# A change to a kernel

A Trainium2 kernel in Tile for eight cores. Each change is traced through the code before it is run; then its result is given, and at the end why.

## The reference

~~~python
import numpy as np
import jax
import jax.numpy as jnp
def _softmax(x, axis=-1):
    return jax.nn.softmax(x, axis=axis)
def _gelu(x):
    return jax.nn.gelu(x, approximate=True)
def _silu(x):
    return jax.nn.silu(x)
def _sigmoid(x):
    return jax.nn.sigmoid(x)
def _layernorm(x, axis=-1, eps=1e-05):
    m = jnp.mean(x, axis=axis, keepdims=True)
    v = jnp.var(x, axis=axis, keepdims=True)
    return (x - m) / jnp.sqrt(v + eps)
def _scatter_add(tgt, idx, src, axis=0):
    return tgt.at[idx].add(src)
def _segment_sum(src, seg, n):
    return jax.ops.segment_sum(src, seg, n)
kernel_name = 'mk_metaformer_d1_conv_nchw512_r2_04bee0'
def setup_float32(seed: int=0):
    np.random.seed(seed)
    _w = jnp.asarray
    def _rec_inputs():
        import jax
        import jax.numpy as jnp
        _gk = jax.random.key(0)
        x = 1.508e-05 + 1 * jax.random.normal(jax.random.fold_in(_gk, 1), (8, 256, 64, 64), jnp.float32)
        return x
    x = _rec_inputs()
    def _L0_conv_setup():
        import jax, jax.numpy as jnp
        import numpy as np
        CHANNELS = [256, 128, 64, 32]
        key = jax.random.key(0)
        x = jax.random.normal(key, (8, 256, 64, 64), dtype=jnp.float32)
        return {'x': x, 'ind': 0}
    _L0_conv_all = _L0_conv_setup()
    _L0_conv_in = {k: v for k, v in _L0_conv_all.items() if k in ()}
    del _L0_conv_all
    def _L0_ffn_setup():
        import jax, jax.numpy as jnp
        import numpy as np
        MARK_AX, OP_ADD, OP_SUB = (0, 1, 2)
        ALU_LO, ALU_HI = (16, 32)
        AX_CARRY_LO, AX_CARRY_HI = (48, 32)
        OPCODE_BASE = 40
        OUTPUT_LO, OUTPUT_HI, CARRY = (64, 72, 80)
        NIB_A, NIB_B, OP_START = (0, 1, 10)
        RESULT, CARRY_OUT = (50, 101)
        GE_POS, GE_DIM = (8, 80)
        OPC_ADD, OPC_SUB = (25, 26)
        B, S, D = (8, 2048, 256)
        def _decode_nibble(x, base):
            return jnp.argmax(x[..., base:base + 16] > 0.5, axis=-1).astype(x.dtype)
        def _pipeline(h, W, b):
            for i in range(3):
                h = jnp.einsum('bspd,od->bspo', h, W[i]) + b[i]
                if i < 2:
                    h = jax.nn.relu(h)
            return h
        key = jax.random.key(0)
        kx, k1, k2, k3, k4 = jax.random.split(key, 5)
        x_bd = jax.random.uniform(kx, (B, S, D), dtype=jnp.float32)
        Wa = jax.random.normal(k1, (3, GE_DIM, GE_DIM), dtype=jnp.float32) * 0.05
        ba = jax.random.normal(k2, (3, GE_DIM), dtype=jnp.float32) * 0.05
        Ws = jax.random.normal(k3, (3, GE_DIM, GE_DIM), dtype=jnp.float32) * 0.05
        bs = jax.random.normal(k4, (3, GE_DIM), dtype=jnp.float32) * 0.05
        return {'x_bd': x_bd, 'Wa': Wa, 'ba': ba, 'Ws': Ws, 'bs': bs}
    _L0_ffn_all = _L0_ffn_setup()
    _L0_ffn_in = {k: v for k, v in _L0_ffn_all.items() if k in ('Wa', 'ba', 'Ws', 'bs')}
    del _L0_ffn_all
    return {'x': x, 'L0_ffn_Wa': _L0_ffn_in['Wa'], 'L0_ffn_ba': _L0_ffn_in['ba'], 'L0_ffn_Ws': _L0_ffn_in['Ws'], 'L0_ffn_bs': _L0_ffn_in['bs']}
def reference_float32(x, L0_ffn_Wa, L0_ffn_ba, L0_ffn_Ws, L0_ffn_bs):
    import jax
    import jax.numpy as jnp
    def _L0_conv_ref(x, ind):
        import jax, jax.numpy as jnp
        import numpy as np
        CHANNELS = [256, 128, 64, 32]
        C = CHANNELS[ind]
        assert x.shape[1] == C
        kernel = jnp.full((C, 1, 3, 3), 1.0 / 9.0, dtype=x.dtype)
        out = jax.lax.conv_general_dilated(x, kernel, window_strides=(1, 1), padding=((1, 1), (1, 1)), feature_group_count=C, dimension_numbers=('NCHW', 'OIHW', 'NCHW'))
        return out
    def _L0_ffn_ref(x_bd, Wa, ba, Ws, bs):
        import jax, jax.numpy as jnp
        import numpy as np
        MARK_AX, OP_ADD, OP_SUB = (0, 1, 2)
        ALU_LO, ALU_HI = (16, 32)
        AX_CARRY_LO, AX_CARRY_HI = (48, 32)
        OPCODE_BASE = 40
        OUTPUT_LO, OUTPUT_HI, CARRY = (64, 72, 80)
        NIB_A, NIB_B, OP_START = (0, 1, 10)
        RESULT, CARRY_OUT = (50, 101)
        GE_POS, GE_DIM = (8, 80)
        OPC_ADD, OPC_SUB = (25, 26)
        B, S, D = (8, 2048, 256)
        def _decode_nibble(x, base):
            return jnp.argmax(x[..., base:base + 16] > 0.5, axis=-1).astype(x.dtype)
        def _pipeline(h, W, b):
            for i in range(3):
                h = jnp.einsum('bspd,od->bspo', h, W[i]) + b[i]
                if i < 2:
                    h = jax.nn.relu(h)
            return h
        x = x_bd
        Bsz, seq, _ = x.shape
        x_ge = jnp.zeros((Bsz, seq, GE_POS, GE_DIM), dtype=x.dtype)
        x_ge = x_ge.at[..., 0, NIB_A].set(_decode_nibble(x, ALU_LO))
        x_ge = x_ge.at[..., 1, NIB_A].set(_decode_nibble(x, ALU_HI))
        x_ge = x_ge.at[..., 0, NIB_B].set(_decode_nibble(x, AX_CARRY_LO))
        x_ge = x_ge.at[..., 1, NIB_B].set(_decode_nibble(x, AX_CARRY_HI))
        x_ge = x_ge.at[..., :, OP_START + OPC_ADD].set(x[..., OPCODE_BASE + OPC_ADD][..., None])
        x_ge = x_ge.at[..., :, OP_START + OPC_SUB].set(x[..., OPCODE_BASE + OPC_SUB][..., None])
        mark = x[..., MARK_AX] > 0.5
        m_add = mark & (x[..., OP_ADD] > 0.5)
        m_sub = mark & ~(x[..., OP_ADD] > 0.5) & (x[..., OP_SUB] > 0.5)
        active = (m_add | m_sub).astype(x.dtype)
        y_add = _pipeline(x_ge, Wa, ba)
        y_sub = _pipeline(x_ge, Ws, bs)
        y = jnp.where(m_add[..., None, None], y_add, jnp.where(m_sub[..., None, None], y_sub, x_ge))
        res_lo = jnp.clip(jnp.round(y[..., 0, RESULT]), 0, 15).astype(jnp.int32)
        res_hi = jnp.clip(jnp.round(y[..., 1, RESULT]), 0, 15).astype(jnp.int32)
        oh_lo = jax.nn.one_hot(res_lo, 16, dtype=x.dtype) * active[..., None]
        oh_hi = jax.nn.one_hot(res_hi, 16, dtype=x.dtype) * active[..., None]
        carry = (jnp.round(y[..., 1, CARRY_OUT]) > 0.5).astype(x.dtype) * active
        out = x
        out = out.at[..., OUTPUT_LO:OUTPUT_LO + 16].add(2.0 * oh_lo)
        out = out.at[..., OUTPUT_HI:OUTPUT_HI + 16].add(2.0 * oh_hi)
        out = out.at[..., CARRY].add(carry)
        return out
    def _gn(v, G=32, eps=1e-05):
        B_, C_, H_, W_ = v.shape
        g = v.reshape(B_, G, C_ // G, H_, W_)
        m = jnp.mean(g, axis=(2, 3, 4), keepdims=True)
        s = jnp.var(g, axis=(2, 3, 4), keepdims=True)
        return ((g - m) / jnp.sqrt(s + eps)).reshape(v.shape)
    def _ln_c(v, eps=1e-06):
        m = jnp.mean(v, axis=1, keepdims=True)
        s = jnp.var(v, axis=1, keepdims=True)
        return (v - m) / jnp.sqrt(s + eps)
    def _ln_t(v, eps=1e-05):
        m = jnp.mean(v, axis=-1, keepdims=True)
        s = jnp.var(v, axis=-1, keepdims=True)
        return (v - m) / jnp.sqrt(s + eps)
    def _to_tokens(v):
        B_, C_, H_, W_ = v.shape
        return v.reshape(B_, C_, H_ * W_).transpose(0, 2, 1)
    def _from_tokens(t, like):
        B_, C_, H_, W_ = like.shape
        return t.transpose(0, 2, 1).reshape(B_, C_, H_, W_)
    x = x + _L0_conv_ref(_ln_c(x), 0)
    t = _to_tokens(x)
    t = t + _L0_ffn_ref(_ln_t(t), L0_ffn_Wa, L0_ffn_ba, L0_ffn_Ws, L0_ffn_bs)
    x = _from_tokens(t, x)
    return x
_drawn_inputs = setup_float32
def setup_float32(seed=0):
    import zlib
    import numpy as np
    out = dict(_drawn_inputs(seed))
    spreads = {}
    factors = {}
    for name, (base, spread) in spreads.items():
        noise = np.random.default_rng([zlib.crc32(name.encode()), seed]).standard_normal(out[name].shape)
        drawn = base * np.exp(spread * noise) if base else spread * noise
        out[name] = jnp.asarray(drawn.astype(out[name].dtype))
    for name, factor in factors.items():
        out[name] = (out[name] * factor).astype(out[name].dtype)
    return out
def setup_inputs():
    return {k: jnp.asarray(v).astype(jnp.bfloat16) for k, v in setup_float32(0).items()}
def reference(**inputs):
    out = reference_float32(**{k: v.astype(jnp.float32) for k, v in inputs.items()})
    return jax.tree.map(lambda v: v.astype(jnp.bfloat16), out)
~~~

## The kernel

This version passes the check below.

~~~python
import numpy as np
import ml_dtypes
from concourse import mybir, bass
from concourse.libnrt import PhysicalAddress, get_dma_mask_from_physical, logical_to_physical_core_id
F32 = mybir.dt.float32
BF = mybir.dt.bfloat16
ACTF = mybir.ActivationFunctionType
OP = mybir.AluOpType
LOADS = [0, 2, 4, 8, 16, 32]
UNITS = [(0, 1), (1, 2)] + [(a, a + 2) for a in range(2, 32, 2)]
CHUNKS = [0, 2] + list(range(4, 33, 4))
DECODE = [(0, 8, "Pool"), (8, 16, "Pool"), (16, 24, "Pool"), (24, 32, "DVE")]
FFN_AFTER = {8: [("d", 0)], 16: [("d", 1), ("g", 0)], 18: [("g", 1), ("p", 0)], 22: [("g", 2)], 24: [("d", 2), ("g", 3), ("p", 1)],
             26: [("g", 4)], 30: [("d", 3), ("g", 5), ("p", 2), ("g", 6), ("g", 7), ("p", 3)]}
PIECES = [(0, 8), (8, 16), (16, 24), (24, 32)]
NB = 7
XN = 12
AHEAD = 0.05
EARLY = 0.5
LEAD = 21
LAT = {("PE", "PE"): 0.0, ("PE", "ACT"): 0.2, ("PE", "DVE"): 0.2, ("ACT", "ACT"): 0.03, ("Pool", "Pool"): 0.105, ("ACT", "Pool"): 0.1}
MAGIC = 12582912.0
def input_shard_spec():
    return {"x": (("core_a", "core_b", "hbm"), None, None, None)}
def _tables():
    p = np.arange(128)
    row, col = p // 64, p % 64
    near = np.abs(col[:, None] - col[None, :]) <= 1
    b_self = near
    b_prev = near & (row[:, None] == 1) & (row[None, :] == 0)
    b_next = near & (row[:, None] == 0) & (row[None, :] == 1)
    ident = np.eye(128)
    nib = np.broadcast_to((16 - np.arange(16))[None, :], (128, 16))
    idx = np.broadcast_to(np.arange(1, 17)[None, :], (128, 16))
    return np.concatenate([b_self, b_prev, b_next, ident, nib, idx], axis=1).astype(ml_dtypes.bfloat16)
def _rows():
    r = np.zeros((1, 789))
    for n in range(2):
        for pos in range(2):
            for k in range(4):
                r[0, (2 * n + pos) * 128 + 32 * k + 6 * n + 5] = 1.0
        r[0, 512 + 34 + 80 + 81 * n] = 1.0
    return r.astype(ml_dtypes.bfloat16)
class Planner:
    def __init__(self):
        self.ops = []
        self.banks = {}
    def add(self, eng, dur, deps, fn, prio, acq=None):
        engs = eng if isinstance(eng, tuple) else (eng,)
        durs = dur if isinstance(dur, tuple) else (dur,) * len(engs)
        self.ops.append(dict(e=dict(zip(engs, durs)), deps=[d for d in deps if d is not None], fn=fn, prio=prio, acq=acq))
        return len(self.ops) - 1
    def users(self, bank_op, ops):
        self.banks.setdefault(bank_op, set()).update(ops)
    def run(self):
        n = len(self.ops)
        end, where = [None] * n, [None] * n
        free = {}
        left = list(range(n))
        order = []
        slots = [0.0] * NB
        n_t = n_f = 0
        held = {}
        t_left = sum(o["acq"] == "T" for o in self.ops)
        of_bank = {}
        for b, us in self.banks.items():
            for u in us:
                of_bank.setdefault(u, []).append(b)
        waiting = {b: set(us) for b, us in self.banks.items()}
        def slot(kind, wanted):
            if not slots or (kind == "T" and wanted and n_t >= NB - 1) or (kind == "F" and t_left and n_f):
                return None
            return min(slots)
        wanted = False
        while left:
            cand = {}
            for i in left:
                o = self.ops[i]
                if any(end[d] is None for d in o["deps"]):
                    continue
                base = 0.0
                if o["acq"]:
                    wanted |= o["acq"] == "F"
                    base = slot(o["acq"], wanted)
                    if base is None:
                        continue
                for g, dur in o["e"].items():
                    r = base
                    for d in o["deps"]:
                        r = max(r, end[d] + LAT.get((where[d], g), 0.13))
                    cand.setdefault(g, []).append((max(r, free.get(g, 0.0)), o["prio"], i, dur))
            best = None
            for g, c in cand.items():
                t0 = min(c)[0]
                pick = min((q for q in c if q[0] <= t0 + (EARLY if q[1] < 25 else AHEAD)), key=lambda q: (q[1], q[0], q[2]))
                if best is None or pick[0] < best[0][0]:
                    best = (pick, g)
            (s, _, i, dur), g = best
            end[i], where[i] = s + dur, g
            if g != "DMA":
                free[g] = end[i]
            if self.ops[i]["acq"]:
                slots.remove(min(slots))
                held[i] = self.ops[i]["acq"]
                t_left -= held[i] == "T"
                n_t += held[i] == "T"
                n_f += held[i] == "F"
            for b in of_bank.get(i, ()):
                waiting[b].discard(i)
                if not waiting[b]:
                    slots.append(max(end[u] for u in self.banks[b]) + 0.15)
                    n_t -= held[b] == "T"
                    n_f -= held[b] == "F"
            order.append((s, len(order), i, g))
            left.remove(i)
        W=4.0
        for g in ("PE","ACT","DVE"):
            b={}
            for s, _, i, gg in order:
                if gg==g: b[int(s//W)]=b.get(int(s//W),0)+self.ops[i]["e"][g]
            print("PLAN",g,' '.join(f"{int(100*b.get(w,0)/W):3d}" for w in range(20)), sum(b.values()))
        for s, _, i, g in sorted(order):
            if self.ops[i]["fn"]:
                self.ops[i]["fn"](g)
        return max(end)
def kernel(tc, ins, outs):
    nc = tc.nc
    x, out = ins["x"], outs[0]
    xv = x[:, :, :, :].rearrange("b (h p) r c -> p h (b r c)", h=2)
    ov = out[:, :, :, :].rearrange("b k r c -> k b (r c)")
    weights = (ins["L0_ffn_Wa"], ins["L0_ffn_Ws"])
    biases = (ins["L0_ffn_ba"], ins["L0_ffn_bs"])
    tab_dram = nc.inline_tensor(_tables(), name="tables")
    row_dram = nc.inline_tensor(_rows(), name="rows")
    NCK = len(CHUNKS) - 1
    with tc.sbuf_pool(name="big", bufs=1) as big, tc.sbuf_pool(name="ring", bufs=3) as ring, \
            tc.psum_pool(name="ps", bufs=1) as ps:
        land = big.tile([128, 8, 8192], BF, name="land")
        landF = big.tile([128, 8, 1024], BF, name="landF")
        xs = big.tile([128, 2, 4096], BF, name="xs")
        xn = big.tile([128, 12, 256], BF, name="xn")
        tab = big.tile([128, 544], BF, name="tab")
        jc = big.tile([128, 2, 256], BF, name="jc")
        mcol = big.tile([128, 1], BF, name="mcol")
        bits = big.tile([128, 32, 64], BF, name="bits")
        s32 = big.tile([128, 32, 32], BF, name="s32")
        base = big.tile([128, 32, 6], BF, name="base")
        feat = big.tile([128, 8, 4, 32], BF, name="feat")
        m_sb = big.tile([128, 32], F32, name="m_sb")
        ssq = big.tile([128, 2, 32], F32, name="ssq")
        junk = [big.tile([128, 256], BF, name=f"junk{i}") for i in range(4)]
        pw = big.tile([80, 2, 2, 81], BF, name="pw")
        w2n = big.tile([81, 277], BF, name="w2n")
        bcol = big.tile([80, 2, 3], BF, name="bcol")
        apad = big.tile([81, 2, 2, 128], BF, name="apad")
        w1t = big.tile([128, 324], BF, name="w1t")
        wz = big.tile([128, 128], BF, name="wz")
        w1 = big.tile([128, 4, 324], BF, name="w1")
        w2 = big.tile([128, 4, 81], BF, name="w2")
        w3 = big.tile([81, 6], BF, name="w3")
        mk = big.tile([128, 2, 32], BF, name="mk")
        act = big.tile([128, 32], F32, name="act")
        ft = big.tile([128, 8, 128], BF, name="ft")
        h2s = [big.tile([81, 2, 512], BF, name=f"h2{i}") for i in range(3)]
        h1 = [big.tile([128, 3, 512], BF, name=f"h1{i}") for i in range(3)]
        bself, bprev, bnext = tab[:, 0:128], tab[:, 128:256], tab[:, 256:384]
        ident, nibw, idx16 = tab[:, 384:512], tab[:, 512:528], tab[:, 528:544]
        own = land[:, 0, :]
        banks, pair = {}, {}
        misc = ps.tile([128, 512], F32, name="misc")
        mps = misc[:, 0:32]
        yps = misc[:, 64:256].rearrange("p (t n k) -> p t n k", n=2, k=3)
        nc.vector.memset(wz[:], 0.0)
        nc.vector.memset(jc[:], -1.0 / 256)
        warm = wz[:].unsqueeze(1).to_broadcast([128, 4, 128])
        nc.vector.memset(mcol[:], 1.0 / 256)
        nc.vector.memset(apad[:], 0.0)
        nc.vector.memset(w2n[:], 0.0)
        nc.vector.memset(base[:, :, 5:6], 1.0)
        hot = ring.tile([128, 1], F32, name="hot")
        nc.scalar.activation(out=hot[:], in_=wz[:, 0:1], func=ACTF.Sqrt)
        def load(i):
            a, b = LOADS[i] * 128, LOADS[i + 1] * 128
            nc.sync.dma_start(out=xs[:, :, a:b], in_=xv[:, :, a:b])
        load(0)
        load(1)
        nc.sync.dma_start(out=tab[:], in_=tab_dram[:, :])
        for i in range(2, len(LOADS) - 2):
            load(i)
        for n in range(2):
            wv = weights[n][:, :, :].rearrange("l o d -> o l d")
            nc.sync.dma_start(out=pw[:, n, :, 0:80], in_=wv[:, 0:3:2, :])
            nc.sync.dma_start(out=w2n[0:80, 34 + 81 * n:114 + 81 * n], in_=wv[:, 1, :])
            nc.sync.dma_start(out=bcol[:, n, :], in_=biases[n][:, :].rearrange("l o -> o l"), allow_slow_non_contiguous=True)
        load(len(LOADS) - 2)
        nc.sync.dma_start(out=apad[80:81].rearrange("p n q c -> p (n q c)"), in_=row_dram[:, 0:512])
        nc.sync.dma_start(out=w2n[80:81, :], in_=row_dram[:, 512:789])
        for h, off in ((0, -160), (0, 96), (1, -32)):
            nc.gpsimd.affine_select(out=jc[:, h, :], in_=jc[:, h, :], pattern=[[1, 256]], compare_op=OP.not_equal,
                                    fill=255.0 / 256, base=off, channel_multiplier=-1)
        P = Planner()
        t_load, t = [], 2.6
        for i in range(len(LOADS) - 1):
            t += 0.2 * (LOADS[i + 1] - LOADS[i]) + (0.42 if i == 2 else 0.0)
            if i == len(LOADS) - 2:
                t_weights = P.add("DMA", t - 2.0, [], None, 0)
            t_load.append(P.add("DMA", t, [], None, 0))
        uses = [0]
        def take():
            uses[0] += 1
            return uses[0], []
        def bank(b):
            if b not in banks:
                banks[b] = ps.tile([128, 512], F32, name="T", bufs=NB)
            return banks[b][:]
        def px(t, n=1):
            v = bank(pair[t]).rearrange("p (a c) -> p a c", a=2)
            return v[:, t % 2 if t > 1 else 0, :] if n == 1 else v
        def bc(ap, n, m):
            return ap.unsqueeze(2).to_broadcast([128, n, m])
        def spans(a, b):
            m = (a // (XN) + 1) * XN
            return [(a, b)] if b <= m else [(a, m), (m, b)]
        def sl(a, b):
            return slice(a % (XN), a % (XN) + b - a)
        def warmup(_):
            for i in range(6):
                nc.tensor.matmul(misc[:], lhsT=wz[:], rhs=warm, start=True, stop=True, skip_group_check=True)
        P.add("PE", 2.5, [], warmup, -1)
        sends = []
        tin, xns, mcps, fins, convs, touts, evacs = {}, {}, {}, {}, [], [], []
        def stage_tin(a, b):
            k = take()[0]
            for t in range(a, b):
                pair[t] = k
            ld = t_load[[i for i in range(len(LOADS) - 1) if LOADS[i] <= b - 1][-1]]
            def f(_):
                for j in range(b - a):
                    c = (a + j) * 128
                    for h in range(2):
                        nc.tensor.matmul(px(a + j), lhsT=xs[:, h, c:c + 128], rhs=jc[:, h, :],
                                         start=(j == 0 and h == 0), stop=True, skip_group_check=True)
            c = P.add("PE", 0.25 * (b - a), [ld], f, 10 * a - LEAD, acq="T")
            for t in range(a, b):
                tin[t] = c
        nsq = [0]
        def square(k, t, deps, prio):
            def f(_):
                nsq[0] += 1
                nc.scalar.activation(out=junk[nsq[0] % 4][:], in_=px(t), func=ACTF.Square, accum_out=ssq[:, k, t:t + 1])
            return P.add("ACT", 0.36, deps, f, prio)
        small = {}
        def stage_a(a, b):
            n, pr = b - a, 10 * a - LEAD
            sq = [square(0, t, [tin[t]], pr) for t in range(a, b)]
            st = {}
            def fsq(_):
                st["s"] = ring.tile([128, 2, 4], F32, name="sa", bufs=6)
                nc.scalar.activation(out=st["s"][:, 0, 0:n], in_=ssq[:, 0, a:b], func=ACTF.Sqrt, scale=81.0 / 256, bias=81e-6)
            c = P.add("ACT", 0.1, sq, fsq, pr)
            c = P.add("DVE", 0.08, [c], lambda _: nc.vector.reciprocal(st["s"][:, 1, 0:n], st["s"][:, 0, 0:n]), pr)
            lo = a
            while lo < b:
                hi = min(b, lo // 2 * 2 + 2)
                prev = [convs[i] for i, (p, q) in enumerate(UNITS[:len(convs)]) if p - 1 < hi - XN and lo - XN < q + 1]
                def fx(_, lo=lo, hi=hi):
                    if hi - lo == 2:
                        nc.vector.tensor_tensor(xn[:, sl(lo, hi), :], px(lo, 2), bc(st["s"][:, 1, lo - a:hi - a], 2, 256), OP.mult)
                    else:
                        nc.vector.tensor_tensor(xn[:, lo % (XN), :], px(lo), st["s"][:, 1, lo - a:hi - a].to_broadcast([128, 256]), OP.mult)
                d = P.add("DVE", 0.07 + 0.267 * (hi - lo), [c] + prev, fx, pr)
                for t in range(lo, hi):
                    xns[t] = d
                lo = hi
        mlast = []
        def means(a, b, prio):
            ld = t_load[[i for i in range(len(LOADS) - 1) if LOADS[i] < b][-1]]
            def mm(_):
                for t in range(a, b):
                    for h in range(2):
                        nc.tensor.matmul(mps[:, t:t + 1], lhsT=xs[:, h, t * 128:t * 128 + 128], rhs=mcol[:],
                                         start=(h == 0), stop=(h == 1), skip_group_check=True)
            c = P.add("PE", 0.055 * (b - a), [ld] + mlast, mm, prio)
            mlast[:] = [P.add("DVE", 0.07, [c], lambda _: nc.vector.tensor_copy(m_sb[:, a:b], mps[:, a:b]), prio)]
            for t in range(a, b):
                mcps[t] = mlast[0]
        def slots(t0, t1):
            a, b = [q for q in PIECES if q[0] <= t0 < q[1]][0]
            v = s32[:, a:b, :].rearrange("p (i k) f -> p k i f", k=4)
            m = (b - a) // 4
            if (t0, t1) == (a, b):
                return v
            k, i = divmod(t0 - a, m)
            if t1 - t0 <= m:
                return v[:, k, i:i + t1 - t0, :]
            return v[:, k:k + (t1 - t0) // m, :, :]
        def S(t):
            return xs[:, :, t * 128:(t + 1) * 128]
        def stage_b(a, b):
            n, pr = b - a, 10 * a
            def conv(_):
                def mm(lo, hi, w, off):
                    for q0, q1 in spans(lo + off, hi + off):
                        o0 = q0 - off
                        o = px(o0, 2) if q1 - q0 == 2 else px(o0)
                        r = xn[:, sl(q0, q1), :] if q1 - q0 == 2 else xn[:, q0 % (XN), :]
                        nc.tensor.matmul(o, lhsT=w, rhs=r, start=False, stop=True, skip_group_check=True)
                mm(a, b, bself, 0)
                if max(a, 1) < b:
                    mm(max(a, 1), b, bprev, -1)
                mm(a, min(b, 31), bnext, 1)
            cvs = [P.add("PE", 0.35 * n, [xns[t] for t in range(max(a - 1, 0), min(b + 1, 32))], conv, pr)]
            convs.append(cvs[-1])
            sq = [square(1, t, cvs, pr) for t in range(a, b)]
            st = {}
            def fsq(_):
                st["s"] = ring.tile([128, 4, 2], F32, name="sb", bufs=6)
                nc.scalar.activation(out=st["s"][:, 0, 0:n], in_=ssq[:, 1, a:b], func=ACTF.Sqrt, scale=0.25 / 256, bias=0.25e-5)
            thr = P.add("ACT", 0.1, sq, fsq, pr)
            rc = P.add("DVE", 0.08, [thr], lambda _: nc.vector.reciprocal(st["s"][:, 1, 0:n], st["s"][:, 0, 0:n]), pr)
            g = P.add("DVE", 0.07, [rc], lambda _: nc.vector.tensor_scalar(st["s"][:, 2, 0:n], st["s"][:, 1, 0:n], 0.5, 1.0, OP.mult, OP.add), pr)
            def pv(lo, hi):
                return px(a, 2)[:, :, lo:hi] if n == 2 else px(a)[:, lo:hi].unsqueeze(1)
            cmp = OP.is_le if [q for q in DECODE if q[0] <= a < q[1]][0][2] == "Pool" else OP.is_gt
            bt = P.add("DVE", 0.07 + 0.067 * n, [thr], lambda _: nc.vector.tensor_tensor(
                bits[:, a:b, :], pv(160, 224), bc(st["s"][:, 0, 0:n], n, 64), cmp), pr + 2)
            uu = P.add("DVE", 0.075, [rc], lambda _: nc.vector.tensor_tensor(
                base[:, a:b, 3:5], pv(225, 227), bc(st["s"][:, 1, 0:n], n, 2), OP.mult), pr + 2)
            def fs(g_):
                for j in range(n):
                    gg, mm, t = st["s"][:, 2, j:j + 1], m_sb[:, a + j:a + j + 1], px(a + j).rearrange("p (h c) -> p h c", h=2)
                    if g_ == "ACT":
                        nc.scalar.activation(out=S(a + j), in_=t, func=ACTF.Identity, scale=gg, bias=mm)
                    else:
                        nc.vector.scalar_tensor_tensor(S(a + j), t, gg, mm.unsqueeze(2).to_broadcast([128, 2, 128]), OP.mult, OP.add)
            ss = [P.add(("DVE", "ACT") if a >= 4 else "DVE", (0.40 * n, 0.45 * n) if a >= 4 else 0.4 * n,
                        [g, mcps[a], mcps[b - 1], bt, uu], fs, pr)]
            fins[(a, b)] = [bt, uu] + ss
            view = lambda: bank(pair[a]).bitcast(BF)[:, 0:512].rearrange("p (h c) -> p h c", h=2)
            def tout(_):
                O = view()
                for j in range(n):
                    for h in range(2):
                        nc.tensor.transpose(O[:, h, j * 128:(j + 1) * 128], S(a + j)[:, h, :], ident)
            to = P.add("PE", 0.11 * n, ss, tout, pr)
            touts.append(to)
            c0, c1 = [c for c in zip(CHUNKS, CHUNKS[1:]) if c[0] <= a < c[1]][0]
            o0 = (a - c0) * 128
            evacs.append(P.add(("DVE", "ACT"), (0.07 + 0.134 * n, 0.05 + 0.213 * n), [to], lambda g: copy(
                g, own[:, c0 * 256:c1 * 256].rearrange("p (h c) -> p h c", h=2)[:, :, o0:o0 + n * 128], view()[:, :, 0:n * 128]), pr))
            P.users(tin[a], evacs[-1:])
            if b == c1:
                kc = CHUNKS.index(c0)
                P.add("Pool", 0.3, evacs[-1:], lambda _: sends[0](kc), -1)
        def weight_prep(prio):
            res = []
            wk = misc[:, 64:388]
            cols = lambda n, pos, f: apad[0:80, n, pos, 6 * n + f::32]
            wide = lambda v: v.to_broadcast([80, 4])
            w = []
            clear = P.add("Pool", 1.1, [], lambda _: nc.gpsimd.memset(w1[:], 0.0), 30)
            def pool(dur, f, d=(t_weights,)):
                w.append(P.add("Pool", dur, list(d), lambda _: f(), prio))
                return w[-1]
            for n in range(2):
                p0 = pw[:, n, 0, :]
                pool(0.13, lambda n=n, p0=p0: nc.gpsimd.tensor_copy(cols(n, 0, 0), wide(p0[:, 0:1])))
                pool(0.13, lambda n=n, p0=p0: nc.gpsimd.tensor_copy(cols(n, 0, 2), wide(p0[:, 1:2])))
                pool(0.15, lambda n=n, p0=p0: nc.gpsimd.tensor_tensor(cols(n, 1, 1), wide(p0[:, 0:1]), wide(p0[:, 1:2]), OP.add))
                for pos in range(2):
                    pool(0.18, lambda n=n, p0=p0, pos=pos: nc.gpsimd.tensor_scalar(
                        apad[0:80, n, pos, :].rearrange("p (k c) -> p k c", k=4)[:, :, 6 * n + 3:6 * n + 5],
                        p0[:, 35:37].unsqueeze(1).to_broadcast([80, 4, 2]), 0.5, None, OP.mult))
                pool(0.13, lambda n=n: nc.gpsimd.tensor_copy(apad[0:80, n, :, 6 * n + 5::32], bcol[:, n, 0:1].unsqueeze(1).to_broadcast([80, 2, 4])))
            pool(0.13, lambda: nc.gpsimd.tensor_copy(w2n[0:80, 114:196:81], bcol[:, :, 1]))
            pool(0.13, lambda: nc.gpsimd.tensor_copy(pw[:, :, 1, 80], bcol[:, :, 2]))
            def step(mm, dur, ev, evd):
                c = P.add("PE", dur, w + mlast, lambda _: mm(), prio)
                c = P.add(("DVE", "ACT"), evd, [c], ev, prio)
                mlast[:] = [c]
                res.append(c)
            def mm1():
                for pos in range(2):
                    for n in range(2):
                        c = (2 * pos + n) * 81
                        nc.tensor.matmul(wk[:, c:c + 81], lhsT=apad[:, n, pos, :], rhs=ident[0:81, 0:81], start=True, stop=True, skip_group_check=True)
            step(mm1, 0.2, lambda g: copy(g, w1t[:], wk), (0.41, 0.32))
            for k in range(4):
                res.append(pool(0.42, lambda k=k: nc.gpsimd.tensor_copy(w1[32 * k:32 * k + 32, k, :], w1t[32 * k:32 * k + 32, :]), (mlast[0], clear)))
            def tr():
                for i, (lo, hi) in enumerate(((34, 162), (162, 277), (0, 115), (115, 196))):
                    nc.tensor.matmul(wk[0:hi - lo, 81 * i:81 * i + 81], lhsT=w2n[:, lo:hi], rhs=ident[0:81, 0:81],
                                     start=True, stop=True, skip_group_check=True)
            def ev(g):
                for lo, hi, rows in ((0, 1, 128), (1, 3, 115), (3, 4, 81)):
                    copy(g, w2[0:rows, lo:hi, :], wk[0:rows, 81 * lo:81 * hi].rearrange("p (i c) -> p i c", c=81))
            step(tr, 0.2, ev, (0.55, 0.5))
            def tr3():
                for n in range(2):
                    nc.tensor.matmul(wk[0:81, 80 * n:80 * n + 80], lhsT=pw[:, n, 1, :], rhs=ident[0:80, 0:80],
                                     start=True, stop=True, skip_group_check=True)
            def ev3(g):
                v = wk[0:81, 0:160].rearrange("p (n c) -> p n c", n=2)
                copy(g, w3[:, 0:2], v[:, :, 50])
                copy(g, w3[:, 2:6].rearrange("p (n c) -> p n c", n=2), v[:, :, 50:80:29])
            step(tr3, 0.1, ev3, (0.15, 0.15))
            return res
        def copy(g, o, i):
            if g == "ACT":
                nc.scalar.activation(out=o, in_=i, func=ACTF.Copy)
            else:
                nc.vector.tensor_copy(o, i)
        def decode(a, b, eng, deps, prio):
            return (decode_pool if eng == "Pool" else decode_dve)(a, b, deps, prio)
        def to_feat(a, b, fs, prio):
            bb = take()[0]
            i0, i1 = a // 4, b // 4
            pt = lambda: bank(bb).bitcast(BF)[:, 0:128 * (i1 - i0)].rearrange("p (i c) -> p i c", c=128)
            def tr(_):
                for i in range(i0, i1):
                    nc.tensor.transpose(pt()[:, i - i0, :], feat[:, i, :, :].rearrange("p k f -> p (k f)"), ident)
            c0_ = c = P.add("PE", 0.06 * (i1 - i0), fs, tr, prio, acq="F")
            c = P.add(("ACT", "DVE"), (0.05 + (i1 - i0) * 0.107, 0.07 + (i1 - i0) * 0.134), [c], lambda g: copy(g, ft[:, i0:i1, :], pt()), prio)
            P.users(c0_, [c])
            return c
        def decode_pool(a, b, deps, prio):
            n = b - a
            cell = {}
            def op(cols, f, d):
                return P.add("Pool", 0.14 + 0.0022 * n * cols, d, lambda _: f(), prio)
            tt = nc.gpsimd.tensor_tensor
            V, Z = (lambda lo, hi, st=1: cell["v"][:, 0:n, lo:hi:st]), (lambda lo, hi, st=1: cell["z"][:, 0:n, lo:hi:st])
            def f0():
                cell["v"] = ring.tile([128, 8, 45], BF, name="pv", bufs=1)
                cell["z"] = ring.tile([128, 8, 45], BF, name="pz", bufs=1)
                cell["t"] = ring.tile([128, 8, 12], BF, name="pt", bufs=1)
                tt(Z(0, 24), bits[:, a:b, 16:64:2], bits[:, a:b, 17:64:2], OP.mult)
            z = op(24, f0, deps + prev_decode[:1])
            v = op(24, lambda: tt(V(0, 24), bits[:, a:b, 16:64:2], Z(0, 24), OP.add), [z])
            lo, m = 0, 24
            while m > 3:
                hi, h = lo + m, m // 2
                t = op(h, lambda lo=lo, hi=hi, h=h: tt(cell["t"][:, 0:n, 0:h], Z(lo, hi, 2), V(lo + 1, hi, 2), OP.mult), [z, v])
                z = op(h, lambda lo=lo, hi=hi, h=h: tt(Z(hi, hi + h), Z(lo, hi, 2), Z(lo + 1, hi, 2), OP.mult), [z])
                v = op(h, lambda lo=lo, hi=hi, h=h: tt(V(hi, hi + h), V(lo, hi, 2), cell["t"][:, 0:n, 0:h], OP.add), [t])
                lo, m = hi, h
            z = op(3, lambda: nc.gpsimd.tensor_scalar(cell["t"][:, 0:n, 0:3], Z(42, 45), -1.0, 1.0, OP.mult, OP.add), [z])
            def fp():
                cell["p"] = ring.tile([128, 8, 4], BF, name="pp", bufs=1)
                nc.gpsimd.tensor_scalar(cell["p"][:, 0:n, 0:3], bits[:, a:b, 0:3], -1.0, 1.0, OP.mult, OP.add)
            p = op(3, fp, deps)
            e0 = op(1, lambda: tt(mk[:, 0, a:b], cell["p"][:, 0:n, 0], cell["p"][:, 0:n, 1], OP.mult), [p])
            e1 = op(1, lambda: tt(cell["p"][:, 0:n, 3], cell["p"][:, 0:n, 0], cell["p"][:, 0:n, 2], OP.mult), [p])
            c = op(3, lambda: tt(base[:, a:b, 0:3], V(42, 45), cell["t"][:, 0:n, 0:3], OP.mult), [z, v])
            e1 = op(1, lambda: tt(mk[:, 1, a:b], cell["p"][:, 0:n, 3], bits[:, a:b, 1], OP.mult), [e1])
            op(1, lambda: tt(act[:, a:b], mk[:, 0, a:b], mk[:, 1, a:b], OP.add), [e0, e1])
            ff = feat[:].rearrange("p i k f -> p (i k) f")
            fs = [op(6, lambda m=m: tt(ff[:, a:b, 6 * m:6 * m + 6], base[:, a:b, :], mk[:, m, a:b].unsqueeze(2).to_broadcast([128, n, 6]), OP.mult),
                     [c, e0, e1]) for m in range(2)]
            return to_feat(a, b, fs, prio)
        def decode_dve(a, b, deps, prio):
            n = b - a
            cell = {}
            def chain(dur, f, d):
                return P.add("DVE", dur, d, lambda _: f(), prio)
            def f0():
                cell["q"] = ring.tile([128, 8, 3, 16], BF, name="qt", bufs=1)
                nc.vector.tensor_tensor(cell["q"][:, 0:n], bits[:, a:b, 16:64].rearrange("p t (k i) -> p t k i", k=3),
                                        nibw.unsqueeze(1).unsqueeze(1).to_broadcast([128, n, 3, 16]), OP.mult)
            c = chain(0.07 + n * 48 / 1920, f0, deps + prev_decode)
            for w in (8, 4, 2, 1):
                def fm(w=w):
                    q = cell["q"][:, 0:n]
                    nc.vector.tensor_tensor(q[:, :, :, 0:w], q[:, :, :, 0:w], q[:, :, :, w:2 * w], OP.max)
                c = chain(0.07 + n * 3 * w / 1920, fm, [c])
            def fz():
                cell["z"] = ring.tile([128, 8, 3], BF, name="z", bufs=1)
                nc.vector.tensor_scalar(cell["z"][:, 0:n], cell["q"][:, 0:n, :, 0], 0.0, 16.0, OP.is_gt, OP.mult)
            c = chain(0.08, fz, [c])
            c = chain(0.1, lambda: nc.vector.tensor_tensor(base[:, a:b, 0:3], cell["z"][:, 0:n], cell["q"][:, 0:n, :, 0], OP.subtract), [c])
            e0 = chain(0.08, lambda: nc.vector.tensor_tensor(mk[:, 0, a:b], bits[:, a:b, 0], bits[:, a:b, 1], OP.mult), deps)
            def f2():
                cell["m"] = ring.tile([128, 8], BF, name="ms0", bufs=1)
                nc.vector.tensor_tensor(cell["m"][:, 0:n], bits[:, a:b, 0], bits[:, a:b, 2], OP.mult)
            e1 = chain(0.08, f2, deps + prev_decode)
            e1 = chain(0.08, lambda: nc.vector.scalar_tensor_tensor(mk[:, 1, a:b], bits[:, a:b, 1], 0.5, cell["m"][:, 0:n], OP.is_lt, OP.mult), [e1])
            chain(0.08, lambda: nc.vector.tensor_tensor(act[:, a:b], mk[:, 0, a:b], mk[:, 1, a:b], OP.add), [e0, e1])
            ff = feat[:].rearrange("p i k f -> p (i k) f")
            fs = []
            for m in range(2):
                fs.append(chain(0.17, lambda m=m: nc.vector.tensor_tensor(
                    ff[:, a:b, 6 * m:6 * m + 6], base[:, a:b, :], mk[:, m, a:b].unsqueeze(2).to_broadcast([128, n, 6]), OP.mult), [c, e0, e1]))
            return to_feat(a, b, fs, prio)
        def relu(g, o, i):
            if g == "ACT":
                nc.scalar.activation(out=o, in_=i, func=ACTF.Relu)
            else:
                nc.vector.tensor_scalar(o, i, 0.0, None, OP.max)
        yops, l2s, done = {}, {}, {}
        EV, EVT = ("ACT", "DVE"), (0.48, 0.6)
        def group(i, deps, prio):
            hb = h1[i % 3]
            h2 = h2s[i % 3]
            h1s, l3 = [], []
            for j, (lo, hi) in enumerate(((0, 128), (128, 243), (243, 324))):
                b, d = take()
                def l1(_, b=b, lo=lo, hi=hi):
                    for k in range(4):
                        nc.tensor.matmul(bank(b)[0:hi - lo, k * 128:(k + 1) * 128], lhsT=w1[:, k, lo:hi], rhs=ft[:, i, :],
                                         start=True, stop=True, skip_group_check=True)
                c0_ = c = P.add("PE", 0.24, deps, l1, prio, acq="F")
                c = P.add(EV, EVT, [c] + l2s.get(i - 3, []), lambda g, b=b, j=j, r=hi - lo: relu(g, hb[0:r, j, :], bank(b)[0:r, :]), prio)
                P.users(c0_, [c])
                h1s.append(c)
            for pos in range(2):
                b, d = take()
                rows = ((0, 0, 128), (1, 1, 115)) if pos == 0 else ((2, 1, 115), (3, 2, 81))
                def l2(_, b=b, rows=rows):
                    for q, (wi, hi, r) in enumerate(rows):
                        nc.tensor.matmul(bank(b)[0:81, :], lhsT=w2[0:r, wi, :], rhs=hb[0:r, hi, :], start=(q == 0), stop=(q == 1), skip_group_check=True)
                c0_ = c = P.add("PE", 0.45, [h1s[hi] for _, hi, _ in rows], l2, prio, acq="F")
                l2s.setdefault(i, []).append(c)
                c = P.add(EV, EVT, [c] + yops.get(i - 3, []), lambda g, b=b, pos=pos: relu(g, h2[:, pos, :], bank(b)[0:81, :]), prio)
                P.users(c0_, [c])
                def l3f(_, pos=pos):
                    for k in range(4):
                        o = yps[:, 4 * i + k, :, 0] if pos == 0 else yps[:, 4 * i + k, :, 1:3]
                        nc.tensor.matmul(o, lhsT=h2[:, pos, k * 128:(k + 1) * 128], rhs=w3[:, 0:2] if pos == 0 else w3[:, 2:6],
                                         start=True, stop=True, skip_group_check=True)
                l3.append(P.add("PE", 0.15, [c], l3f, prio))
            yops[i] = l3
        def post(pi, prio):
            a, b = PIECES[pi]
            n = b - a
            deps = [d for i in range(a // 4, b // 4) for d in yops[i]]
            st = {}
            def ch(dur, f, d):
                return P.add("DVE", dur, d, lambda _: f(), prio)
            def f0():
                st["y0"] = ring.tile([128, 8, 3], F32, name="y0", bufs=2)
                st["y1"] = ring.tile([128, 8, 3], F32, name="y1", bufs=2)
                st["e"] = ring.tile([128, 8, 2], BF, name="e", bufs=2)
                st["c"] = ring.tile([128, 8], BF, name="c", bufs=2)
                st["eq"] = ring.tile([128, 2, 8, 16], BF, name="eq", bufs=2)
                nc.vector.tensor_tensor(st["y0"][:, 0:n], yps[:, a:b, 0, :], mk[:, 0, a:b].unsqueeze(2).to_broadcast([128, n, 3]), OP.mult)
            c0 = ch(0.12, f0, deps + done.get(pi - 2, []))
            gat = [d for u, f in fins.items() if a <= u[0] < b for d in f]
            def fgat():
                nc.gpsimd.tensor_copy(slots(a, b), xs[:, 1, a * 128:b * 128].rearrange("p (k i c) -> p k i c", k=4, c=128)[:, :, :, 96:128])
            gt = P.add("Pool", 0.1 + n * 32 / 1000, gat, lambda _: fgat(), prio)
            c1 = ch(0.12, lambda: nc.vector.tensor_tensor(st["y1"][:, 0:n], yps[:, a:b, 1, :], mk[:, 1, a:b].unsqueeze(2).to_broadcast([128, n, 3]), OP.mult), [c0])
            c = ch(0.12, lambda: nc.vector.tensor_tensor(st["y0"][:, 0:n], st["y0"][:, 0:n], st["y1"][:, 0:n], OP.add), [c0, c1])
            cc_ = ch(0.1, lambda: nc.vector.scalar_tensor_tensor(st["c"][:, 0:n], st["y0"][:, 0:n, 2], 0.5, act[:, a:b], OP.is_gt, OP.mult), [c])
            cc_ = ch(0.1, lambda: nc.vector.tensor_tensor(slots(a, b)[:, :, :, 16], slots(a, b)[:, :, :, 16], st["c"][:, 0:n].rearrange("p (k i) -> p k i", k=4), OP.add), [cc_, gt])
            y = lambda: st["y1"][:, 0:n, 0:2]
            c = ch(0.1, lambda: nc.vector.tensor_scalar(y(), st["y0"][:, 0:n, 0:2], 0.0, 15.0, OP.max, OP.min), [c])
            c = ch(0.1, lambda: nc.vector.tensor_scalar(y(), y(), MAGIC, MAGIC - 1.0, OP.add, OP.subtract), [c])
            c = ch(0.1, lambda: nc.vector.tensor_tensor(st["e"][:, 0:n], y(), act[:, a:b].unsqueeze(2).to_broadcast([128, n, 2]), OP.mult), [c])
            last = [cc_]
            q = ch(0.07 + n * 32 / 960, lambda: nc.vector.tensor_tensor(
                st["eq"][:, :, 0:n], st["e"][:, 0:n, :].rearrange("p t w -> p w t").unsqueeze(3).to_broadcast([128, 2, n, 16]),
                idx16.unsqueeze(1).unsqueeze(1).to_broadcast([128, 2, n, 16]), OP.is_equal), [c])
            q = ch(0.07 + n * 32 / 3840, lambda: nc.vector.tensor_scalar(st["eq"][:, :, 0:n], st["eq"][:, :, 0:n], 2.0, None, OP.mult), [q])
            for w in range(2):
                def fs(w=w):
                    d = slots(a, b)[:, :, :, 8 * w:8 * w + 16]
                    nc.vector.tensor_tensor(d, d, st["eq"][:, w, 0:n].rearrange("p (k i) f -> p k i f", k=4), OP.add)
                last = [ch(0.07 + n * 16 / 960, fs, [q] + last)]
            done[pi] = last
            m = n // 4
            bb, d = take()
            pt = lambda: bank(bb).bitcast(BF)[:, 0:128 * m].rearrange("p (i c) -> p i c", c=128)
            def tr(_):
                for i in range(m):
                    nc.tensor.transpose(pt()[:, i, :], s32[:, a + 4 * i:a + 4 * i + 4, :].rearrange("p k f -> p (k f)"), ident)
            c0_ = c = P.add("PE", 0.06 * m, last, tr, prio, acq="F")
            o = landF[:, 0, a * 32:b * 32].rearrange("p (i c) -> p i c", i=m)
            c = P.add(("ACT", "DVE"), (0.05 + 0.107 * m, 0.07 + 0.134 * m), [c], lambda g: copy(g, o, pt()), prio)
            P.users(c0_, [c])
            P.add("Pool", 0.3, [c], lambda _: sends[0](NCK + pi), -1)
        prev_decode = [P.add("Pool", 0.9, [], lambda _: nc.gpsimd.memset(feat[:], 0.0), 30)]
        nexta = 0
        wp, fd = [], {}
        def ffn(what, prio):
            kind, i = what
            if kind == "d":
                a, b, eng = DECODE[i]
                deps = [d for u, f in fins.items() if a <= u[0] < b for d in f]
                c = decode(a, b, eng, deps, prio)
                prev_decode[:] = [c]
                for j in range(a // 4, b // 4):
                    fd[j] = c
            elif kind == "g":
                group(i, [fd[i]] + wp, prio)
            else:
                post(i, prio)
        for a, b in ((0, 4), (4, 8), (8, 16), (16, 32)):
            means(a, b, 5 * a + 12)
        wp = weight_prep(175)
        for a, b in UNITS:
            while nexta < len(UNITS) and (nexta == 0 or UNITS[nexta - 1][1] < min(b + 1, 32)):
                p, q = UNITS[nexta]
                stage_tin(p, q)
                stage_a(p, q)
                nexta += 1
            stage_b(a, b)
            for k, what in enumerate(FFN_AFTER.get(a, ())):
                ffn(what, (10 * a + 25 if what[0] == "d" else (900 if what[0] == "p" else 1000) + 10 * a + 20 + 10 * k))
        def store(lo, hi, a, b):
            src = land[:, lo:hi, a * 256:b * 256].rearrange("p b (h c) -> p h b c", h=2)
            for ch0, p0, p1, h in ((96, 0, 128, 0), (224, 0, 32, 1), (0, 32, 96, 1)):
                nc.sync.dma_start(out=ov[ch0:ch0 + p1 - p0, lo:hi, a * 128:b * 128], in_=src[p0:p1, h])
        def store_f(lo, hi, a, b):
            w = (b - a) * 32
            for k in range(4):
                px = a * 128 + k * w
                nc.sync.dma_start(out=ov[64:96, lo:hi, px:px + w], in_=landF[32 * k:32 * k + 32, lo:hi, a * 32:b * 32])
        NP = len(PIECES)
        def send(k):
            for arm in tc.SwitchCoreId([mybir.EngineType.Pool], n=256):
                r = arm.logical % 8
                if r == 0:
                    if k == 0:
                        cc.wait_entry_barrier(synchronizes=[land[:, 1:8, :], landF[:, 1:8, :]])
                    continue
                dst = PhysicalAddress.from_phys(logical_to_physical_core_id(arm.logical - r, arm.node_id_4, trn_type="TRN2"), node_id=arm.node_id_4)
                t, a, b = (land, CHUNKS[k] * 256, CHUNKS[k + 1] * 256) if k < NCK else (landF, PIECES[k - NCK][0] * 32, PIECES[k - NCK][1] * 32)
                cc.remote_dma(t[:, r, a:b], t[:, 0, a:b], remote_sem=cc.sems[k], pid=dst.pnc, routing_id=dst.rid,
                              dma_engine_mask=get_dma_mask_from_physical(arm.pa.phys, dst.phys))
        sends.append(send)
        with tc.collective(replica_groups=[list(range(8))], shared_outs=[land[:, 1:8, :], landF[:, 1:8, :]], sems=NCK + NP) as cc:
            with tc.manual_schedule(engines={mybir.EngineType.PE, mybir.EngineType.Activation, mybir.EngineType.DVE, mybir.EngineType.Pool}):
                P.run()
            for arm in tc.SwitchCoreId([mybir.EngineType.Pool, mybir.EngineType.SP], n=256):
                r = arm.logical % 8
                base_id = arm.logical - r
                dst = PhysicalAddress.from_phys(logical_to_physical_core_id(base_id, arm.node_id_4, trn_type="TRN2"), node_id=arm.node_id_4)
                if r == 0:
                    n = sum(get_dma_mask_from_physical(logical_to_physical_core_id(base_id + s, arm.node_id_4, trn_type="TRN2"), dst.phys).bit_count()
                            for s in range(1, 8))
                    for k in range(NCK):
                        cc.wait_inc(cc.sems[k], n, acquire=[land[:, 1:8, CHUNKS[k] * 256:CHUNKS[k + 1] * 256]])
                    for k, (a, b) in enumerate(PIECES):
                        cc.wait_inc(cc.sems[NCK + k], n, acquire=[landF[:, 1:8, a * 32:b * 32]])
                    store(0, 1, CHUNKS[0], CHUNKS[1])
                    store(1, 8, CHUNKS[0], CHUNKS[1])
                    for k in range(1, NCK):
                        store(0, 8, CHUNKS[k], CHUNKS[k + 1])
                    for a, b in PIECES:
                        store_f(0, 8, a, b)
~~~

## The check

Each version is built for the chip and then run in the instruction-level simulator with its race detector on. The run must end, and the outputs must be finite and agree with the reference within bounds. A version can fail by a data race, a semaphore race, a deadlock, NaN or inf, wrong values, a read of memory that it has not written, or a refusal by the build. The simulator fills memory that was never written with NaN and refuses most reads of bytes that still belong to an earlier tile. Tile gives a tile its slot at its first write; tiles of one tag take their slots in the order in which the code first writes them, while other ready work may be reordered; a deadlock over slots is found when the kernel is built.

## Change 1, to the kernel above

~~~diff
--- before.py
+++ after.py
@@ -33,6 +33,14 @@
     nib = np.broadcast_to((16 - np.arange(16))[None, :], (128, 16))
     idx = np.broadcast_to(np.arange(1, 17)[None, :], (128, 16))
     return np.concatenate([b_self, b_prev, b_next, ident, nib, idx], axis=1).astype(ml_dtypes.bfloat16)
+def _center():
+    c = np.arange(256)
+    j = np.full((128, 2, 256), -1.0 / 256)
+    for h in range(2):
+        ch = (c + 96) % 256 - 128 * h
+        ok = (ch >= 0) & (ch < 128)
+        j[ch[ok], h, c[ok]] = 255.0 / 256
+    return j.reshape(128, 512).astype(ml_dtypes.bfloat16)
 def _rows():
     r = np.zeros((1, 789))
     for n in range(2):
@@ -131,6 +139,7 @@
     weights = (ins["L0_ffn_Wa"], ins["L0_ffn_Ws"])
     biases = (ins["L0_ffn_ba"], ins["L0_ffn_bs"])
     tab_dram = nc.inline_tensor(_tables(), name="tables")
+    jc_dram = nc.inline_tensor(_center(), name="center")
     row_dram = nc.inline_tensor(_rows(), name="rows")
     NCK = len(CHUNKS) - 1
     with tc.sbuf_pool(name="big", bufs=1) as big, tc.sbuf_pool(name="ring", bufs=3) as ring, \
@@ -171,7 +180,6 @@
         mps = misc[:, 0:32]
         yps = misc[:, 64:256].rearrange("p (t n k) -> p t n k", n=2, k=3)
         nc.vector.memset(wz[:], 0.0)
-        nc.vector.memset(jc[:], -1.0 / 256)
         warm = wz[:].unsqueeze(1).to_broadcast([128, 4, 128])
         nc.vector.memset(mcol[:], 1.0 / 256)
         nc.vector.memset(apad[:], 0.0)
@@ -182,6 +190,7 @@
         def load(i):
             a, b = LOADS[i] * 128, LOADS[i + 1] * 128
             nc.sync.dma_start(out=xs[:, :, a:b], in_=xv[:, :, a:b])
+        nc.sync.dma_start(out=jc[:], in_=jc_dram[:, :].rearrange("p (h c) -> p h c", h=2))
         load(0)
         load(1)
         nc.sync.dma_start(out=tab[:], in_=tab_dram[:, :])
@@ -195,11 +204,8 @@
         load(len(LOADS) - 2)
         nc.sync.dma_start(out=apad[80:81].rearrange("p n q c -> p (n q c)"), in_=row_dram[:, 0:512])
         nc.sync.dma_start(out=w2n[80:81, :], in_=row_dram[:, 512:789])
-        for h, off in ((0, -160), (0, 96), (1, -32)):
-            nc.gpsimd.affine_select(out=jc[:, h, :], in_=jc[:, h, :], pattern=[[1, 256]], compare_op=OP.not_equal,
-                                    fill=255.0 / 256, base=off, channel_multiplier=-1)
         P = Planner()
-        t_load, t = [], 2.6
+        t_load, t = [], 2.65
         for i in range(len(LOADS) - 1):
             t += 0.2 * (LOADS[i + 1] - LOADS[i]) + (0.42 if i == 2 else 0.0)
             if i == len(LOADS) - 2:
@@ -601,8 +607,13 @@
             while nexta < len(UNITS) and (nexta == 0 or UNITS[nexta - 1][1] < min(b + 1, 32)):
                 p, q = UNITS[nexta]
                 stage_tin(p, q)
-                stage_a(p, q)
                 nexta += 1
+                if p < 4:
+                    stage_a(p, q)
+                elif p % 4 == 0:
+                    stage_tin(p + 2, q + 2)
+                    nexta += 1
+                    stage_a(p, q + 2)
             stage_b(a, b)
             for k, what in enumerate(FFN_AFTER.get(a, ())):
                 ffn(what, (10 * a + 25 if what[0] == "d" else (900 if what[0] == "p" else 1000) + 10 * a + 20 + 10 * k))
~~~

### Trace

1. The hunks, in order.
 - `_center()` is new: a [128, 512] bf16 table.
 - `jc_dram` is a new inline DRAM tensor named "center".
 - The DVE memset of `jc` goes.
 - A DMA on `nc.sync` fills `jc[:]` ahead of `load(0)`.
 - Three Pool `affine_select` instructions on `jc` go, and the planner's load clock starts at 2.65 rather than 2.6.
 - In the unit loop, from p = 4 on, two `stage_tin` calls are followed by one `stage_a(p, q + 2)` over four tiles. This touches tag "T" (7 banks), tag "sa" (6 bufs, [128, 2, 4]), the `xn` ring of 12, `ssq`, `nexta` and `convs`.

2. Does the table hold the old values? The old selects fill where `base + c - p == 0`. For h=0, base -160 gives c = p+160 (p 0..95), and base 96 gives c = p-96 (p 96..127). For h=1, base -32 gives c = p+32. In the new code `ch = (c + 96) % 256 - 128 * h`. For h=0, c=160 gives 0, c=255 gives 95, c=0 gives 96 and c=31 gives 127. For h=1, c=32 gives 0 and c=159 gives 127. The same cells are set. 255/256 needs eight significant bits, so bf16 holds it exactly, and -1/256 is a power of two. The flattened column is h*256+c, which `"p (h c) -> p h c", h=2` undoes. The values are identical.

3. Who writes `jc` before its first read? The only reader is `rhs=jc[:, h, :]` in `stage_tin`. The sync DMA writes all of `[128, 2, 256]`, bf16 to bf16, with no cast and partitions in dim 0 on both sides, so it is legal on that queue. The Trainium skill's DMA page says that queue order does not order completion and that the full semaphore count does. The DMA is issued outside `manual_schedule` but under Tile, which records the write to `jc` and gives the matmul its wait. The planner's 2.65 only ranks work and is not a synchronisation. Nothing else reads the removed memset or selects, and the warmup uses `wz`, which still has its memset. The remaining Pool work takes no input from `jc`.

4. The loop by hand.
 - b=1 needs an end of at least 2: units (0,1) and (1,2) are added, each with its own `stage_a`.
 - b=2 needs 3: (2,4) is added; p=2 is below 4.
 - b=4 needs 5: p=4 calls `stage_tin(4,6)`, `stage_tin(6,8)` and `stage_a(4,8)`; `nexta` moves by two.
 - b=6 needs 7: the end is 8, so nothing is added.
 - b=8 needs 9: p=8. So p is a multiple of 4 each time, and the case p ≥ 4 with p % 4 == 2, which would lose a `stage_a`, never occurs.
 - Middle: unit (14,16) adds (16,20).
 - Last: unit (26,28) needs 29 and adds `stage_tin(28,30)`, `stage_tin(30,32)` and `stage_a(28,32)`; `nexta` reaches 17, the length of `UNITS` (2 + 15). For (28,30) and (30,32) the loop is closed.

 Every tile has `tin` and `xns` before `stage_b` looks them up.

5. Does `stage_a` with n = 4 fit? The ring tile is `[128, 2, 4]`; Sqrt writes `[:, 0, 0:4]` from `ssq[:, 0, a:a+4]`, and the reciprocal writes `[:, 1, 0:4]`. The pair loop gives (4,6) with scalars 0:2 and (6,8) with scalars 2:4. Each pair uses `px(lo, 2)`, whose two tiles share a bank through `pair[t]`, so no operand crosses banks. `lo=lo, hi=hi` are bound per lambda. The multiply has one PSUM tensor and one SBUF scalar broadcast. `sl(lo, hi)` for lo=10 is 10..12, and for lo=12 is 0..2; lo is even and so is 12, so no pair wraps. In bounds.

6. Can an `xn` slot be overwritten while a convolution still has to read it? `prev` takes only convolutions already in `convs`, and four tiles are now planned at once, so one might be missing.
 - p=12: `stage_a(12,16)` is planned before `stage_b(10,12)`, with `convs` reaching (8,10). It overwrites tiles 0..3; the last reader of tile 3 is unit (4,6), which is present.
 - p=24: it overwrites 12..15; the last reader is (16,18), with `convs` up to (20,22).
 - p=28: it overwrites 16..19; the last reader is (20,22), with `convs` up to (24,26).

 In general the last reader starts at p-8 and the list ends at the unit starting at p-4. The condition `p - 1 < hi - XN and lo - XN < q + 1` selects them: for lo=26, hi=28 it gives (12,14), (14,16) and (16,18). The reader always precedes the writer in the emitted order. For lo=10, hi=12 it picks convolution (0,1), an extra dependency that is harmless. This closes the suspicion.

7. Can the "T" slots jam, since a four-tile `stage_a` needs both of its banks before any multiply? Unit (p-2, p) frees its bank after its convolution, which needs `xns[p]`, which needs `tin` of (p,p+2) and (p+2,p+4). That is three banks at most for the oldest unit. `slot` lets T hold up to 6 once F is wanted. `tin` depends only on loads, whose planned times do not decrease, and its priority rises with a, so banks are taken in unit order. With six held, they include the oldest unit and its next two, so progress continues and `cand` does not run empty. F takes one bank while T remains, and that bank's evacuation needs already planned work: an `l1` of group i waits on `l2s` of i-3, whose lower priority number wins the slot. The full planner order cannot be replayed on paper, which leaves some risk here, but no cycle appears.

8. Are the tile slots consistent with the emitted order? Emission is sorted by planned start, and a slot returns only at its evacuation's end plus 0.15, so each first write of a "T" tile follows the last reader of an older one. "sa" has fewer tiles than before: 3 + 7. For "pp" (1 buf), `fp` depends on `deps` alone, so could the next decode take it early? Its `deps` are the next eight tiles' `fins`, while the previous decode's reads of `cell["p"]` are short Pool steps that become ready early and carry a lower priority number. An overtaking would need eight tiles to finish within those few steps; the regrouping does not compress tiles that far.

9. Does the PSUM accumulation survive? `stage_tin` uses `start` only on its first matmul, so `first_mm` clears the bank's bits before the other tile of the pair is written. By the Trainium skill's PSUM page, the later write without the flag then overwrites where bits are clear, and the convolution with `start=False` adds where they are set. Each `stage_tin` still owns one bank; the second call takes a new one via `take()`, so no clear reaches the first pair. Accesses of two engines to one bank of one tile are ordered by Tile.

10. Are the cross-core parts altered? `send(k)` still depends on the evacuations at chunk ends, `CHUNKS` and the semaphores are untouched, and the removed Pool selects carried no wait of the collective. SBUF grows by nothing, since `jc` was already allocated.

11. Weighing. The riskiest new access is the four-tile multiply into `xn`; the `prev` list with (p-4, p-2) already in `convs` closes it. Next is the matmul's read of `jc`, closed by the DMA issued under Tile before it. The remaining doubt is a planner order that cannot be replayed fully. The forecast is that the version passes.

Verdict before the run: it passes the check (chance of passing: 90 in 100).

### Result

The version passed the check.

## Why change 1 passed

A near version gave wrong values:

~~~text
AssertionError: relative error 1.416011e+00 > 2e-2
assert 1.4160112949225987 < 0.02
~~~

From that version to this one:

~~~diff
--- before.py
+++ after.py
@@ -38,5 +38,5 @@
     j = np.full((128, 2, 256), -1.0 / 256)
     for h in range(2):
-        ch = (c + 160) % 256 - 128 * h
+        ch = (c + 96) % 256 - 128 * h
         ok = (ch >= 0) & (ch < 128)
         j[ch[ok], h, c[ok]] = 255.0 / 256
@@ -608,6 +608,11 @@
                 p, q = UNITS[nexta]
                 stage_tin(p, q)
-                stage_a(p, q)
                 nexta += 1
+                if p < 4:
+                    stage_a(p, q)
+                elif p % 4 == 0:
+                    stage_tin(p + 2, q + 2)
+                    nexta += 1
+                    stage_a(p, q + 2)
             stage_b(a, b)
             for k, what in enumerate(FFN_AFTER.get(a, ())):
~~~

The change moves the rotated identity in `jc` from three Pool selects to the host table `_center()`. It could most easily have broken at the rotation, which `ch = (c + 96) % 256 - 128 * h` keeps right. The old bases -160, 96 and -32 put channel 0 at column 160, channel 96 at column 0 and channel 128 at column 32; +96 gives the same.

The later reads by column range and the stores fix that layout. `pv(160, 224)` takes channels 0 to 63, `pv(225, 227)` takes 65 and 66 (`OPCODE_BASE` 40 plus 25 and 26), and `store` writes h 0, partition 0, to output channel 96.

The near version had `(c + 160) % 256`, which puts channel 64 at column 160 and channel 160 at column 0. Each output channel k then receives the data of channel k + 64 (mod 256), and the decode reads the wrong flags. Its message, relative error 1.416, is close to √2, which fits two unrelated signals of equal size. The values stay finite. The deciding rule is the code's own column map; no skill page is needed. The regrouped `stage_a` is not the repair: the near version had the one-unit calls of the earlier passing kernel.

For the regrouping, the list `prev` still holds the last reader of every overwritten `xn` slot: at p=28 that is unit (20,22), with `convs` up to (24,26).

The trace in hindsight. The forecast was right. Step 2 decided it: it recomputed the rotation at the ends of each run of columns, on the very line on which the near version failed.

Step 7 is false in "an `l1` of group i waits on `l2s` of i-3". `l1` is added with `deps` alone; the `relu` evacuation has `[c] + l2s.get(i - 3, [])`, so an `l1` may hold the one F bank while its evacuation waits.

Step 7 left the planner's order unreplayed, and the part of step 8 on "pp" rested on estimated timing. The pass settles both for this build and simulator run only; nothing is shown about a chip.

To carry over. When on-chip index selects are replaced by a host-built table, evaluate old and new index formulas at the wrap points (here columns 0, 32 and 160) and compare them with the column ranges that later reads and stores assume.
